# A change to a kernel

A Trainium2 kernel in raw Bass. Each change is traced through the code before it is run; then its result is given, and at the end why.

## The inputs

From the reference program:

~~~python
kernel_name = 'mk_xattn_ffn_d2_seqx_r8_9e6200'
~~~

The reference program's inputs, by name, type and shape:

~~~text
x: float32 [16, 256, 128]
ctx_512: float32 [16, 64, 64]
L0_xattn_Wk: float32 [128, 128]
L0_xattn_bk: float32 [128]
L0_xattn_Wq: float32 [128, 128]
L0_xattn_bq: float32 [128]
L0_xattn_Wv: float32 [128, 128]
L0_xattn_bv: float32 [128]
L0_xattn_Wck: float32 [64, 128]
L0_xattn_bck: float32 [128]
L0_xattn_Wcq: float32 [128, 128]
L0_xattn_bcq: float32 [128]
L0_xattn_Wcv: float32 [64, 128]
L0_xattn_bcv: float32 [128]
L0_xattn_Wp: float32 [128, 128]
L0_xattn_bp: float32 [128]
L0_ffn_w1_w: float32 [512, 128]
L0_ffn_w1_s: float32 [512]
L0_ffn_w2_w: float32 [512, 128]
L0_ffn_w2_s: float32 [512]
L0_ffn_h1_w: float32 [512, 512]
L0_ffn_h1_s: float32 [512]
L0_ffn_h2_w: float32 [512, 512]
L0_ffn_h2_s: float32 [512]
L0_ffn_w3_w: float32 [128, 512]
L0_ffn_w3_s: float32 [128]
L1_xattn_ln1_g: float32 [128]
L1_xattn_ln1_b: float32 [128]
L1_xattn_ln2_g: float32 [128]
L1_xattn_ln2_b: float32 [128]
L1_xattn_a1_wq: float32 [16, 128, 32]
L1_xattn_a1_wk: float32 [16, 128, 32]
L1_xattn_a1_wv: float32 [16, 128, 32]
L1_xattn_a1_li1_w: float32 [512, 128]
L1_xattn_a1_li1_b: float32 [128]
L1_xattn_a1_lnx_g: float32 [128]
L1_xattn_a1_lnx_b: float32 [128]
L1_xattn_a1_lny_g: float32 [128]
L1_xattn_a1_lny_b: float32 [128]
L1_xattn_a1_ln3_g: float32 [128]
L1_xattn_a1_ln3_b: float32 [128]
L1_xattn_a1_li2_w: float32 [128, 512]
L1_xattn_a1_li2_b: float32 [512]
L1_xattn_a1_li3_w: float32 [512, 128]
L1_xattn_a1_li3_b: float32 [128]
L1_xattn_a2_wq: float32 [16, 128, 32]
L1_xattn_a2_wk: float32 [16, 64, 32]
L1_xattn_a2_wv: float32 [16, 64, 32]
L1_xattn_a2_li1_w: float32 [512, 128]
L1_xattn_a2_li1_b: float32 [128]
L1_xattn_a2_lnx_g: float32 [128]
L1_xattn_a2_lnx_b: float32 [128]
L1_xattn_a2_lny_g: float32 [64]
L1_xattn_a2_lny_b: float32 [64]
L1_xattn_a2_ln3_g: float32 [128]
L1_xattn_a2_ln3_b: float32 [128]
L1_xattn_a2_li2_w: float32 [128, 512]
L1_xattn_a2_li2_b: float32 [512]
L1_xattn_a2_li3_w: float32 [512, 128]
L1_xattn_a2_li3_b: float32 [128]
L1_ffn_gate_w: float32 [8, 128]
L1_ffn_gate_b: float32 [8]
L1_ffn_w1: float32 [8, 128, 512]
L1_ffn_b1: float32 [8, 512]
L1_ffn_w2: float32 [8, 512, 128]
L1_ffn_b2: float32 [8, 128]
~~~

## The kernel

This version passes the check below. Parts that the changes do not touch are left out, as marked.

~~~python
from collections import namedtuple
from contextlib import ExitStack, contextmanager
import numpy as np
import concourse.bass as bass
from concourse import mybir
from concourse.alu_op_type import AluOpType as ALU
F32 = mybir.dt.float32
F16 = mybir.dt.float16
BF16 = mybir.dt.bfloat16
U32 = mybir.dt.uint32
I32 = mybir.dt.int32
ACT = mybir.ActivationFunctionType
X = mybir.AxisListType.X
P = 128
B, T, C, CC, TC = 16, 256, 128, 64, 64
# ... lines 16 to 20 left out
EPS = 1e-5
# ... lines 22 to 27 left out
class Prog:
    def __init__(self, nc, ctx, io):
        self.nc, self.ctx, self.io = nc, ctx, io
        self.turn, self.old = 0, []
    def sb(self, name, shape, dt=F32, ctx=None):
        return (ctx or self.ctx).enter_context(self.nc.sbuf_tensor(name, shape, dt))
    def sem(self, name):
        return self.nc.alloc_semaphore(name)
# ... lines 36 to 42 left out
        before = self.nc.snapshot_sems()
# ... lines 44 to 51 left out
def spread(pieces, start, end, slots):
    return [int((start + (end - start) * k / pieces) * slots) for k in range(pieces)]
def at(places, slot):
    return [k for k, s in enumerate(places) if s == slot]
# ... lines 56 to 61 left out
def constants(pr):
    nc = pr.nc
    pr.ident = pr.sb("ident", [P, P])
# ... lines 65 to 71 stand in the diff
    for m in (pr.ident, pr.ident16, pr.identb):
        nc.gpsimd.memset(m[:, :], 0.0).then_inc(s, 1)
    nc.gpsimd.memset(pr.hide_later[:, :, :], 0.0).then_inc(s, 1)
    nc.gpsimd.memset(pr.pow_half[:, :], -0.5).then_inc(s, 1)
# ... lines 76 to 78 left out
    for m in (pr.ident, pr.ident16, pr.identb):
# ... lines 80 to 84 left out
    pr.first = pr.sb("first", [P, 8])
# ... lines 86 to 90 left out
class LayerNorm:
    def __init__(self, pr, name, tiles, mem, twice=False, add=False, old=None):
        self.nc, self.tiles, self.twice, self.add = pr.nc, tiles, twice, add
        if old:
            self.stat, self.mv, self.tmp, self.rstd = old.stat, old.mv, old.tmp, old.rstd
        else:
            self.stat = pr.sb(name + "_stat", [P, tiles, 6], F32, mem)
            self.mv = pr.sb(name + "_mv", [P, tiles, 2], F32, mem)
            self.tmp = pr.sb(name + "_tmp", [P, 3, tiles], F32, mem)
            self.rstd = pr.sb(name + "_rstd", [P, tiles], F32, mem)
        self.pow_half, self.pow_one = pr.pow_half, pr.pow_one
        self.stats_done, self.aggr_done = pr.sem(name + "_stats"), pr.sem(name + "_aggr")
        self.var_ready, self.rstd_ready = pr.sem(name + "_var"), pr.sem(name + "_rstd")
        if twice:
            self.pow_done = pr.sem(name + "_pow")
    def vector_stats(self, n, src, rows=P):
        v, tiles = self.nc.vector, self.tiles
        mv = self.mv[0:rows]
        for t in range(tiles):
            inst = v.bn_stats(self.stat[0:rows, t, :], src[:, t, :])
        inst.then_inc(self.stats_done, 1)
        v.wait_ge(self.stats_done, n + 1)
        for t in range(tiles):
            inst = v.bn_aggr(mv[:, t, :], self.stat[0:rows, t, :])
        inst.then_inc(self.aggr_done, 1)
        if self.add:
            return
        v.wait_ge(self.aggr_done, n + 1)
        v.tensor_scalar(self.tmp[0:rows, 0, :], mv[:, :, 1], EPS, None, ALU.add).then_inc(self.var_ready, 1)
    def gpsimd_rstd(self, n, rows=P):
        g = self.nc.gpsimd
        mv, tmp, r = self.mv[0:rows], self.tmp[0:rows], self.rstd[0:rows, :]
        half, minus = self.pow_half[0:rows, 0:self.tiles], self.pow_one[0:rows, 0:self.tiles]
        if self.add:
            g.wait_ge(self.aggr_done, n + 1)
            g.tensor_scalar(tmp[:, 0, :], mv[:, :, 1], EPS, None, ALU.add).then_inc(self.var_ready, 1)
        g.wait_ge(self.var_ready, n + 1)
        if not self.twice:
            g.tensor_tensor(r, tmp[:, 0, :], half, ALU.pow).then_inc(self.rstd_ready, 1)
            return
        g.tensor_tensor(tmp[:, 1, :], tmp[:, 0, :], minus, ALU.pow)
        g.tensor_tensor(r, tmp[:, 0, :], half, ALU.pow).then_inc(self.pow_done, 1)
        g.wait_ge(self.pow_done, 4 * n + 1)
        g.tensor_tensor(tmp[:, 2, :], mv[:, :, 1], tmp[:, 1, :], ALU.mult).then_inc(self.pow_done, 1)
        g.wait_ge(self.pow_done, 4 * n + 2)
        g.tensor_scalar(tmp[:, 2, :], tmp[:, 2, :], EPS, None, ALU.add).then_inc(self.pow_done, 1)
        g.wait_ge(self.pow_done, 4 * n + 3)
        g.tensor_tensor(tmp[:, 1, :], tmp[:, 2, :], half, ALU.pow).then_inc(self.pow_done, 1)
        g.wait_ge(self.pow_done, 4 * n + 4)
        g.tensor_tensor(r, r, tmp[:, 1, :], ALU.mult).then_inc(self.rstd_ready, 1)
    def vector_normalise(self, n, out, src, rows=P):
        v = self.nc.vector
        v.wait_ge(self.rstd_ready, n + 1)
        for t in range(self.tiles):
# ... lines 145 to 150 stand in the diff
        self.sem = pr.sem(tag + "_w")
    def add(self, name, shape, *pairs):
        m = self.tiles[name] = self.pr.sb(f"{self.tag}_w_{name}", shape, F32, self.mem)
        self.loads += [(m[...] if part is None else part(m), source) for part, source in pairs]
    def start(self, engine=None):
        for to, source in self.loads:
# ... lines 157 to 160 left out
    def arrived(self, engine):
        engine.wait_ge(self.sem, 16 * len(self.loads))
    def __getitem__(self, name):
        return self.tiles[name]
class Ring:
    def __init__(self, size):
        self.size, self.uses, self.place, self.drain = size, [], {}, {}
        self.drained = {"a": 0, "v": 0}
    def add(self, use, engine):
# ... lines 170 to 172 left out
        self.drain[use] = engine, self.drained[engine]
    def slot(self, use):
        return self.place[use] % self.size
    def full(self, use):
        return self.place[use] + 1
# ... lines 178 to 180 left out
def l0_attention(pr, mem, ffn, meanwhile):
    nc, io, psum = pr.nc, pr.io, pr.psum
    D, G, W = 8, 4, 32
    NM = 3 * D
    HIDE = 30000.0
    SCALE = 1.0 / float(np.sqrt(D))
    U, M, NV = 10, 8, 5
# ... lines 188 to 215 left out
    zT = [pr.sb(f"a_zT{i}", [P, T], F32, mem) for i in range(2)]
    ctx2 = [pr.sb(f"a_ctx2{i}", [CC, P], F32, mem) for i in range(2)]
# ... lines 218 to 221 left out
    QT = [pr.sb(f"a_QT{i}", [P, 2, G, T], F16, mem) for i in range(3)]
    KT = [pr.sb(f"a_KT{i}", [P, G, T], F16, mem) for i in range(3)]
# ... lines 224 to 237 left out
    z_ready, ctx_ready, high, khigh, low = (pr.sem("a_" + x) for x in ("z", "ctx", "high", "khigh", "low"))
    pro_full, pro_a, pro_v = (pr.sem("a_pro_" + x) for x in ("full", "a", "v"))
# ... lines 240 to 247 left out
    def batches(n, u, slots):
        pairs = [(part, *divmod(U * n + u - slot, U)) for part, slot in slots.items()]
        return [(part, batch) for part, batch, rest in pairs if rest == 0 and 0 <= batch < B]
# ... lines 251 to 254 left out
    ring = Ring(2)
# ... lines 256 to 263 left out
    rows = lambda j: slice(W * j, W * j + W)
# ... lines 265 to 271 left out
        engine, count = ring.drain[use]
# ... lines 273 to 278 left out
        bank = bank_of(use)
# ... lines 280 to 285 left out
        elif kind in ("qk0", "qk1"):
# ... lines 287 to 292 left out
        elif kind in ("ck", "cv"):
# ... lines 294 to 300 left out
        elif kind in ("q0", "q1"):
# ... lines 302 to 521 left out
        bank = bank_of(use)
# ... lines 523 to 588 left out
        bank = bank_of(use)
# ... lines 590 to 593 left out
        elif kind in ("q0", "q1"):
# ... lines 595 to 617 left out
    def scalar_scores(n, u):
# ... lines 619 to 624 left out
        nc.scalar.activation(prob[unit % 5][:, :, 0:width], psum[:, first:first + 2, 0:width], ACT.Exp,
                             scale=SCALE).then_inc(exp_done, 1)
# ... lines 627 to 642 left out
    def gpsimd_context(n):
        if n >= 2:
            nc.gpsimd.wait_ge(pro_full, ring.full(("cv", n - 2)))
        nc.gpsimd.wait_ge(pr.ctxT_in, 16)
        nc.gpsimd.tensor_copy(ctx2[n % 2][:, :].rearrange("c (a t) -> c a t", a=2),
                              pr.ctxT[:, n:n + 1, :].to_broadcast([CC, 2, TC])).then_inc(ctx_ready, 1)
# ... lines 649 to 693 left out
    for slot in (tensor_slot, vector_slot, scalar_slot, gpsimd_slot):
# ... lines 695 to 699 left out
class FirstFfn:
    def __init__(self, pr, mem):
        self.nc, self.io, self.x = pr.nc, pr.io, pr.x
        w = self.w = Weights(pr, mem, "f")
        for name in ("w1_s", "w2_s", "h1_s", "h2_s"):
            w.add(name, [P, K4], (None, pr.io["L0_ffn_" + name]))
        w.add("w3_s", [P, C], (None, pr.io["L0_ffn_w3_s"].partition_broadcast(P)))
        self.start = w.start
        self.shapes = {"w1_w": [P, HID], "w2_w": [P, HID], "h1_w": [P, K4, HID], "h2_w": [P, K4, HID], "w3_w": [P, K4, C]}
        self.parts = {x: [pr.sb(f"f_{x}{half}", shape, F16, mem) for half in "hl"] for x, shape in self.shapes.items()}
        self.z = [pr.sb(f"f_z{i}", [P, 4, C], F32, mem) for i in range(2)]
        self.ln = LayerNorm(pr, "f_ln", 4, mem)
        self.high, self.low, self.z_ready, self.pro_full = (
            pr.sem("f_" + x) for x in ("high", "low", "z", "pro_full"))
        self.pieces = [("w1_w", None), ("w2_w", None), *(("h1_w", k) for k in range(K4)),
                       *(("h2_w", k) for k in range(K4)), ("w3_w", None)]
    def stage(self, mem):
        self.w.mem = mem
# ... lines 718 to 721 left out
    def gpsimd_split(self, i):
# ... lines 723 to 725 left out
        whole, high, low = (m[...] if k is None else m[:, k, :] for m in (self.w[name], *self.parts[name]))
# ... lines 727 to 729 left out
    def vector_normed(self, n, k):
        tokens = self.x[:, 4 * n:4 * n + 4, :]
        if k == 0:
            self.ln.vector_stats(n, tokens)
        else:
            if n >= 2:
                self.nc.vector.wait_ge(self.pro_full, n - 1)
            self.ln.vector_normalise(n, self.z[n % 2], tokens).then_inc(self.z_ready, 1)
def l0_ffn(pr, mem, early, before, after, meanwhile):
    nc, psum = pr.nc, pr.psum
    w, parts, z, ln, z_ready, pro_full = early.w, early.parts, early.z, early.ln, early.z_ready, early.pro_full
    w.arrived(nc.scalar), w.arrived(nc.vector)
    nc.tensor.wait_ge(early.low, len(early.pieces))
    def pair(name, shape):
        return [pr.sb(f"f_{name}{x}", shape, F16, mem) for x in "hl"]
    spare = [pr.xo[:, 4 * i:4 * i + 4, :].rearrange("p t c -> p (t c)") for i in range(7)]
    gate, whole, zT, res = spare[0:2], spare[2:4], [], pr.xo[:, 24:28, :]
    for m in spare[4:6]:
        halves = m.bitcast(F16)
        zT.append([halves[:, 0:N4], halves[:, N4:2 * N4]])
# ... lines 750 to 753 left out
    full, act_done, gated, low_done = (pr.sem("f_" + x) for x in ("full", "act", "gated", "lows"))
    y_full, y_out, added = (pr.sem("f_" + x) for x in ("y_full", "y_out", "added"))
    NB = TILES // 4
    SLOTS = 16
    LAST = SLOTS - 2
# ... lines 759 to 764 stand in the diff
        return s if after.FIRST <= s <= LAST else None
    def last_slot(n, slot):
# ... lines 767 to 772 left out
        ring = (0, 1, 4) if n == NB - 1 else (0, 1, 2, 3)
        return psum[:, ring[u % len(ring)], :]
    def tensor_product(n, u):
        p, bank = n % 2, bank_of(n, u)
# ... lines 777 to 796 left out
        (wh, wl), (xh, xl) = parts[("h1_w", "h2_w")[layer]], hT[layer]
# ... lines 798 to 805 left out
        bank = psum[:, 4, :]
# ... lines 807 to 816 left out
        bank = psum[:, 6, :]
# ... lines 818 to 822 left out
        (wh, wl), (xh, xl) = parts["w3_w"], hlast
        to = slice(t * P, t * P + P)
# ... lines 825 to 848 left out
        bank = bank_of(n, 2 * m + 1)
# ... lines 850 to 864 left out
    def vector_closing(n):
        tokens = pr.x[:, 4 * n:4 * n + 4, :]
# ... lines 867 to 873 left out
    def vector_program():
        for n in range(-1, NB + 1):
            for slot in range(SLOTS):
# ... lines 877 to 891 left out
                if 0 <= n - 1 and 4 in at(LAST_CLOSE if n == NB else CLOSE, slot):
                    vector_closing(n - 1)
                if 0 <= n + 1 < NB and slot in PRO:
                    nc.vector.wait_ge(zT_high, n + 2)
                    nc.vector.tensor_tensor(zT[(n + 1) % 2][1], psum[:, 4, :], zT[(n + 1) % 2][0],
                                            ALU.subtract).then_inc(zT_low, 1)
                if last_slot(n, slot) is not None:
                    before.vector_slot(last_slot(n, slot))
# ... lines 900 to 905 stand in the diff
        nc.scalar.wait_ge(full, 16 * n + 2 * m + 1)
        if m >= 2:
            nc.scalar.wait_ge(gated, 4 * n + m - 1)
        nc.scalar.activation(gate[m % 2], bank_of(n, 2 * m), ACT.Silu, scale=w["w1_s"][:, m:m + 1]).then_inc(act_done, 1)
    def scalar_high(n, m):
        nc.scalar.wait_ge(gated, 4 * n + m + 1)
        nc.scalar.activation(hT[0][0][:, m, :], whole[m % 2], ACT.Copy).then_inc(act_done, 1)
    def scalar_next(n, u):
        m, bank, out = u % 4, bank_of(n, u), outputs(u, n)
        scale = w[("h1_s", "h2_s")[u // 4 - 2]][:, m:m + 1]
        nc.scalar.wait_ge(full, 16 * n + u + 1)
        nc.scalar.wait_ge(low_done, 12 * n + u - 5)
        nc.scalar.activation(whole[m % 2], bank, ACT.Gelu, scale=scale)
        nc.scalar.activation(out[0][:, m, :], bank, ACT.Gelu, scale=scale).then_inc(act_done, 1)
    def scalar_program():
        for n in range(-1, NB + 1):
            for slot in range(SLOTS):
# ... lines 923 to 928 left out
                if n + 1 < NB and slot in PRO:
                    nc.scalar.wait_ge(pro_full, n + 2)
                    nc.scalar.activation(zT[(n + 1) % 2][0], psum[:, 4, :], ACT.Copy).then_inc(zT_high, 1)
# ... lines 932 to 935 left out
    def gpsimd_program():
        for s in range(before.tail, before.LAST + 1):
            before.gpsimd_slot(s)
        nc.gpsimd.wait_ge(before.av_done, before.values)
        for n in range(2, NB):
# ... lines 941 to 946 stand in the diff
    meanwhile()
    tensor_program()
# ... lines 949 to 951 left out
def mha_weights(pr, mem, tag, pre, norm):
    w = Weights(pr, mem, tag)
    ck = C if pre == "a1" else CC
    q = lambda x: pr.io[f"L1_xattn_{x}"]
    for name, rows in (("wq", C), ("wk", ck), ("wv", ck)):
        w.add(name, [rows, HID], (None, q(f"{pre}_{name}")))
    w.add("li1", [P, K4, C], (None, q(pre + "_li1_w")))
    for name, source, rows in (("gx", "lnx_g", C), ("bx", "lnx_b", C), ("gy", "lny_g", ck), ("by", "lny_b", ck)):
# ... lines 960 to 972 left out
def mha_ffn(pr, mem, tag, w, dst, tiles, old, before, meanwhile, after=None, routing=None):
# ... lines 974 to 977 left out
    zT = [tiles[2], pr.sb(tag + "_zT1", [P, N4], F32, mem)]
# ... lines 979 to 981 left out
    z_ready, pro_full, zT_ready = (pr.sem(f"{tag}_{x}") for x in ("z", "pro_full", "zT"))
    full, act_done, y_full, y_out, added = (pr.sem(f"{tag}_{x}") for x in ("full", "act", "y_full", "y_out", "added"))
    if routing:
        added, routing.before = routing.added, before
# ... lines 986 to 990 left out
        after.tokens_done, after.banks_free, after.banks_free_at, after.done = added, act_done, 4 * NB, -2
# ... lines 992 to 1033 left out
        bank, to = psum[:, 4, :], slice(t * P, t * P + P)
# ... lines 1035 to 1047 left out
    def vector_closing(n):
        tokens = dst[:, 4 * n:4 * n + 4, :]
# ... lines 1050 to 1060 left out
    def vector_normed(n, k):
        tokens = src[:, 4 * n:4 * n + 4, :]
# ... lines 1063 to 1070 left out
        for slot in slots:
# ... lines 1072 to 1107 left out
    def scalar_hidden(n, m):
# ... lines 1109 to 1111 left out
        nc.scalar.activation(hT[n % 2][:, m, :], psum[:, (4 * n + m) % 3, :], ACT.Gelu,
                             bias=w["b2"][:, m:m + 1]).then_inc(act_done, 1)
# ... lines 1114 to 1171 left out
class SelfAttention:
    U, G, D = 8, 4, 32
# ... lines 1174 to 1177 left out
    SOONER, FIRST_SLOT = 19, {"z": -19, "q0": -15, "k0": -15}
# ... lines 1179 to 1182 left out
    units, values = U * B, G * B
    OUTS = 1
    SCALE = float(D) ** -0.5
    def __init__(self, pr, mem, tag, w):
        self.pr, self.nc, self.w, self.tag = pr, pr.nc, w, tag
        G, H2 = self.G, range(3)
        sb = lambda name, shape, dt=F32: pr.sb(f"{tag}_{name}", shape, dt, mem)
        self.z = [sb(f"z{i}", [P, 2, C]) for i in range(2)]
        self.zi = sb("zi", [P, 2, C])
        self.zT = [sb("zTx", [P, T]), sb("zTy", [P, T])]
        self.zTh = [sb("zTxh", [P, T], F16), sb("zTyh", [P, T], F16)]
        self.zTl = [sb("zTxl", [P, T], F16), sb("zTyl", [P, T], F16)]
        self.halves = {x: [sb(f"{x}{half}", [P, HID], F16) for half in "hl"] for x in ("wq", "wk", "wv")}
        self.QT = [[sb(f"QT{half}{i}", [P, G, T], F16) for half in "hl"] for i in H2]
        self.KT = [[sb(f"KT{half}{i}", [P, G, T], F16) for half in "hl"] for i in H2]
        self.V = [sb(f"V{i}", [P, 2, HID]) for i in H2]
        self.nm = sb("nm", [P, 2, P], F16)
        self.group_row = sb("group_row", [P, G, P], F16)
        self.group_col = sb("group_col", [P, G, self.D])
        self.group = sb("group", [P, G])
        self.ln_in = LayerNorm(pr, tag + "_lni", 2, mem, twice=True)
        self.ln_x = LayerNorm(pr, tag + "_lnx", 2, mem)
        sem = lambda name: pr.sem(f"{tag}_{name}")
        self.split_high, self.split_low, self.z_there = sem("split_high"), sem("split_low"), sem("z_there")
        self.u_done, self.u_ready, self.z_ready, self.z_low = sem("u_done"), sem("u_ready"), sem("z"), sem("z_low")
        self.pro_full, self.pro_a, self.pro_v, self.high = sem("pro_full"), sem("pro_a"), sem("pro_v"), sem("high")
        self.max_full, self.max_done = sem("max_full"), sem("max")
        self.st_full, self.exp_done, self.sel_done = sem("st_full"), sem("exp"), sem("sel")
        self.sums_done, self.av_done, self.num_out = sem("sums_done"), sem("av"), sem("num")
        self.sums_out = sem("sums_out")
        self.rden_done, self.rb_there, self.oT_ready = sem("rden"), sem("rb"), sem("oT")
        self.biased, self.xo_done, self.x_done = sem("biased"), sem("xo_done"), sem("x_done")
        self.prepared = sem("prepared")
        self.ring, self.highs = Ring(2), {}
        for s in range(self.FIRST, self.LAST + 1):
            for use in self.parts(s, self.SLOT):
                self.ring.add(use, "v" if use[0][0] in "qk" else "a")
                if use[0][0] in "qk":
                    self.highs[use] = len(self.highs) + 1
# ... lines 1222 to 1224 left out
        sb = lambda name, shape, dt=F32: self.pr.sb(f"{self.tag}_{name}", shape, dt, mem)
# ... lines 1226 to 1242 left out
    def tokens(self, m, n):
        return m[:, 2 * n:2 * n + 2, :]
# ... lines 1245 to 1247 left out
        v, G, done = self.nc.vector, self.G, self.prepared
# ... lines 1249 to 1258 left out
        high, low = self.halves[x]
# ... lines 1260 to 1265 left out
        engine, count = self.ring.drain[use]
# ... lines 1267 to 1271 left out
        t, (part, n) = self.nc.tensor, use
        kind, bank = part[0], self.bank_of(use)
# ... lines 1274 to 1280 left out
        elif kind in "qk":
# ... lines 1282 to 1393 left out
        v, un = self.nc.vector, self.tokens(self.pr.u, n)
# ... lines 1395 to 1417 left out
    def vector_low(self, use):
        (kind, k), n = use[0], use[1]
        high, low = (self.QT if kind == "q" else self.KT)[n % 3]
# ... lines 1421 to 1452 left out
        for part, n in self.parts(s, self.VECTOR):
# ... lines 1454 to 1462 left out
        a, (part, n), bank = self.nc.scalar, use, self.bank_of(use)
# ... lines 1464 to 1473 left out
        elif part[0] in "qk":
# ... lines 1475 to 1484 left out
    def scalar_scores(self, unit):
# ... lines 1486 to 1490 left out
        a.activation(self.prob[unit % 4][:, :, :], self.pr.psum[:, first:first + 2, :], ACT.Exp,
                     scale=self.SCALE).then_inc(self.exp_done, 1)
# ... lines 1493 to 1506 left out
        for half, n in self.parts(s, {0: 6, 1: 10}):
# ... lines 1508 to 1542 left out
    def gpsimd_output(self, n):
        g, un = self.nc.gpsimd, self.tokens(self.pr.u, n)
# ... lines 1545 to 1551 left out
        for part, n in self.parts(s, {"in": -28, "unnormed": -24, "x": -21, "biased": 20, "output": 23}):
# ... lines 1553 to 1571 left out
    def run(self):
# ... lines 1573 to 1576 left out
        for s in range(self.done + 1, self.tail):
            self.scalar_slot(s)
        for s in range(self.done + 1, self.tail_gpsimd):
# ... lines 1580 to 1583 left out
class CrossAttention:
    U, G, D = 8, 4, 32
    SLOT = {"v": -7, "z": -13, "nm": -3, "o": 21, "k": -10, "q0": -9, "q1": -9}
    COPIED = {**SLOT, "v": -6}
# ... lines 1588 to 1594 stand in the diff
    RSTDS = {8 * B - 9: [0], 8 * B - 7: [1]}
    units, values = 2 * B, 2 * B
    OUTS = 1
    SCALE = float(D) ** -0.5
    def kept(pr, mem, tag):
        sb = lambda name, shape, dt: pr.sb(f"{tag}_{name}", shape, dt, mem)
        return sb("oT1", [P, K4, T], F32), sb("ones", [P, P], F16), sb("offset_high", [P, C], F16), sb("offset", [P, C], F16)
    def __init__(self, pr, mem, tag, w, tiles, kept):
        self.pr, self.nc, self.w, self.tag = pr, pr.nc, w, tag
        G, H2 = self.G, range(2)
# ... lines 1605 to 1614 stand in the diff
        self.V = [sb(f"V{i}", [P, H // 2, self.D]) for i in H2]
        self.nm = sb("nm", [P, 2, P], F16)
        self.nmT = [sb(f"nmT{i}", [P, T], F16) for i in H2]
        self.prob = [sb(f"prob{i}", [P, 2, 2 * T]) for i in range(3)]
        *self.num, self.rb, first = tiles
        second, self.ones, self.offset_high, self.offset = kept
        self.oT = [first, second]
# ... lines 1622 to 1633 stand in the diff
        self.offset_made, self.offset_there = sem("offset_made"), sem("offset_there")
        self.xo_done, self.more_done, self.x_done = sem("xo_done"), sem("more_done"), sem("x_done")
        self.ring, self.highs = Ring(2), {}
# ... lines 1637 to 1641 left out
    def parts(self, s, slots):
        last = self.U * (B - 1)
        pairs = [(part, *divmod(s - slot, self.U)) for part, slot in slots.items()]
        return [(part, batch) for part, batch, rest in pairs
# ... lines 1646 to 1652 stand in the diff
        return m[:, 2 * n:2 * n + 2, :]
    def row2(self, name):
# ... lines 1655 to 1657 left out
            return [0]
        return [n for _, n in self.parts(s, {0: self.MAXIMA}) if n]
# ... lines 1660 to 1666 stand in the diff
                        ALU.add).then_inc(done, 1)
        v.wait_ge(done, 2)
        for e in range(2):
            for a in range(2):
                for h in range(2):
                    half = self.chosen[TC * a:TC * a + TC, e, h, :].rearrange("p (k r) -> p k r", r=8)
                    v.memset(half[:, :, 4 * e + 2 * a + h], 1.0)
        v.tensor_copy(self.group_row[:, :, :], self.group[:, :].unsqueeze(2).to_broadcast([P, G, TC])).then_inc(done, 1)
    def gpsimd_split(self, i):
        g, x = self.nc.gpsimd, ("wq", "wk", "wv")[i]
        high, low = self.halves[x]
        if i == 0:
            self.w.arrived(g)
            self.gpsimd_offset()
        rows = slice(0, P if x == "wq" else CC)
        g.tensor_copy(high[rows, :], self.w[x][:, :]).then_inc(self.split_high, 1)
        g.wait_ge(self.split_high, i + 1)
        g.tensor_tensor(low[rows, :], self.w[x][:, :], high[rows, :], ALU.subtract).then_inc(self.split_low, 1)
    def gpsimd_offset(self):
        g, made, there = self.nc.gpsimd, self.offset_made, self.offset_there
        g.memset(self.ones[:, :], 1.0).then_inc(made, 1)
# ... lines 1688 to 1693 stand in the diff
        g.wait_ge(there, 2)
    def tensor_drained(self, use):
        engine, count = self.ring.drain[use]
        if engine == "a":
            self.nc.tensor.wait_ge(self.pro_a, count)
        else:
            self.nc.tensor.wait_ge(self.pro_v, count)
    def tensor_projection(self, use):
        t, (part, n) = self.nc.tensor, use
        bank = self.bank_of(use)
        zT, cT = self.zT, self.cT
# ... lines 1705 to 1726 stand in the diff
                g = 2 * int(part[1]) + i
                to, cols = bank[:, i * T:i * T + T], slice(g * P, g * P + P)
                t.matmul(to, wh[:, cols], zT[1][:, :], start=(i == 0), stop=False, skip_group_check=True)
                t.matmul(to, wl[:, cols], zT[1][:, :], start=False, stop=False, skip_group_check=True)
                inst = t.matmul(to, wh[:, cols], zT[2][:, :], start=False, stop=True, skip_group_check=True)
        elif part == "v":
            for (x, y) in ((1, 0), (1, 1), (2, 0)):
# ... lines 1734 to 1740 stand in the diff
            for i in range(2):
                inst = t.transpose(bank.bitcast(F16)[:, i * P:i * P + P], self.nm[:, i, :], self.pr.ident16[:, :])
        else:
# ... lines 1744 to 1746 left out
            for i in range(2):
                t.matmul(bank[:, i * P:i * P + P], self.ones[:, :], self.offset[:, :], start=(i == 0), stop=False,
# ... lines 1749 to 1753 left out
        inst.then_inc(self.pro_full, 1)
# ... lines 1755 to 1774 left out
        to = lambda i, j: self.pr.psum[TC * (j % 2):TC * (j % 2) + TC, 2 * e + j // 2, i * T:i * T + T]
# ... lines 1776 to 1817 left out
    def tensor_slot(self, s):
# ... lines 1819 to 1822 left out
        for e, n in self.parts(s, self.VALUES):
            self.tensor_values(n, e)
# ... lines 1825 to 1831 stand in the diff
            self.ln_in.vector_stats(n, un)
        elif k == 1:
# ... lines 1834 to 1850 stand in the diff
        v.wait_ge(self.max_full, n + 1)
        if n:
            v.wait_ge(self.pro_full, self.ring.full(("nm", n - 1)))
# ... lines 1854 to 1857 left out
    def vector_low(self, use):
        part, n = use
        if part == "k":
            (high, low), bank = (m[:, :, :].rearrange("p g t -> p (g t)") for m in self.KT[n % 2]), self.bank_of(use)[:, 0:T]
# ... lines 1862 to 1864 left out
        self.nc.vector.wait_ge(self.high, self.highs[use])
        self.nc.vector.tensor_tensor(low, bank, high, ALU.subtract).then_inc(self.pro_v, 1)
    def output(self, v, n):
        out = self.tokens(self.pr.xo, n)
        v.wait_ge(self.pro_a, self.ring.drain[("o", n)][1])
        v.tensor_tensor(out, self.res[:, :, :], self.tokens(self.pr.u, n), ALU.add).then_inc(self.xo_done, 1)
# ... lines 1871 to 1877 left out
    def vector_scaled(self, n):
# ... lines 1879 to 1881 left out
        if n >= 2:
            v.wait_ge(self.pro_full, self.ring.full(("o", n - 2)))
        v.tensor_tensor(self.oT[n % 2][:, :, :], self.num[n % 2][:, :, :], self.rb[:, :, :], ALU.mult).then_inc(self.oT_ready, 1)
    def vector_slot(self, s):
# ... lines 1886 to 1897 left out
        for k, n in self.parts(s, self.NORMED) + ([(0, 0)] if s == self.FIRST else []):
            self.vector_normed(n, k)
    def scalar_projection(self, use):
        a, (part, n), bank = self.nc.scalar, use, self.bank_of(use)
        a.wait_ge(self.pro_full, self.ring.full(use))
# ... lines 1903 to 1913 stand in the diff
        elif part[0] == "q":
            k = int(part[1])
            a.activation(self.QT[n % 2][0][:, 2 * k:2 * k + 2, :].rearrange("p g t -> p (g t)"), bank,
                         ACT.Copy).then_inc(self.high, 1)
        elif part == "v":
            a.activation(self.V[n % 2][:, :, :].rearrange("p i d -> p (i d)"), bank[:, 0:T], ACT.Copy).then_inc(self.pro_a, 1)
        elif part == "nm":
            a.activation(self.nmT[n % 2][:, :], bank.bitcast(F16)[:, 0:T], ACT.Copy).then_inc(self.pro_a, 1)
        else:
            if n:
                a.wait_ge(self.xo_done, n)
            a.activation(self.res[:, :, :].rearrange("p t c -> p (t c)"), bank[:, 0:T], ACT.Copy).then_inc(self.pro_a, 1)
    def scalar_scores(self, n, e):
# ... lines 1927 to 1930 left out
        a.activation(self.prob[unit % 3][:, :, :], self.pr.psum[:, 2 * e:2 * e + 2, :], ACT.Exp,
                     scale=self.SCALE).then_inc(self.exp_done, 1)
# ... lines 1933 to 1946 left out
    def gpsimd_unnormed(self, n):
        g, zi = self.nc.gpsimd, self.zi[:, :, :]
        g.wait_ge(self.u_done, 2 * n + 1)
        g.tensor_tensor(zi, zi, self.row2("g"), ALU.mult).then_inc(self.u_done, 1)
        g.wait_ge(self.u_done, 2 * n + 2)
        g.tensor_tensor(self.tokens(self.pr.u, n), zi, self.row2("b"), ALU.add).then_inc(self.u_ready, 1)
# ... lines 1953 to 1963 stand in the diff
            self.output(g, n)
        g.wait_ge(self.xo_done, n + 1)
        if n:
            g.wait_ge(self.x_done, n)
        g.tensor_tensor(self.more[:, :, :], self.tokens(self.pr.u, n), self.tokens(self.pr.xo, n), ALU.add).then_inc(self.more_done, 1)
# ... lines 1969 to 1974 stand in the diff
            self.ln_in.gpsimd_rstd(n)
        for _, n in self.parts(s, {0: -23}):
            self.gpsimd_unnormed(n)
        for _, n in self.parts(s, {"output": self.OUTPUT}):
# ... lines 1979 to 1985 stand in the diff
            y.wait_ge(self.rden_done, n + 1)
# ... lines 1987 to 1992 left out
    def run(self):
        for s in range(self.done + 1, self.tail):
            self.tensor_slot(s)
        for s in range(self.done + 1, self.tail_vector):
# ... lines 1997 to 2006 left out
    pr.tokens_in = nc.dram_tensor("expert_in", [E * CAP + TILES * P, ROW], F32).ap()
    pr.empty = pr.sb("empty", [P, CT, ROW])
    spare = pr.sb("spare", [P, CT], I32)
    pr.spare, pr.empty_made, pr.cleared = spare, pr.sem("empty_made"), pr.sem("cleared")
def by_tile(rows, first, tiles=CT):
    return rows[first:first + tiles * P, :].rearrange("(t p) c -> p t c", p=P)
def clear_rows(pr):
    g, made = pr.nc.gpsimd, pr.empty_made
# ... lines 2015 to 2021 left out
class Gate:
    def __init__(self, pr, mem):
        self.pr, self.nc = pr, pr.nc
        sb = lambda name, dt=F32: pr.sb("gate_" + name, [P, E], dt, mem)
        self.w, self.b, self.high, self.rows = sb("w"), sb("b"), sb("high", F16), sb("rows", F16)
        self.loaded, self.cleared, self.split, self.ready = (pr.sem("gate_" + x) for x in ("loaded", "cleared", "split", "ready"))
# ... lines 2028 to 2041 left out
class Routing:
    def __init__(self, pr, mem, dst, gate):
        self.gate = gate
        self.pr, self.nc, self.dst = pr, pr.nc, dst.rearrange("b (t p) c -> p (b t) c", p=P)
        self.out_rows = dst.rearrange("b t c -> (b t) c")
        io, sb, sem = pr.io, lambda name, shape, dt=F32: pr.sb("m_" + name, shape, dt, mem), lambda x: pr.sem("m_" + x)
        self.w1 = [sb(f"w1_{i}", [P, HID]) for i in range(3)]
        self.w2 = [sb(f"w2_{i}", [P, K4, C]) for i in range(2)]
        self.b1 = [sb(f"b1_{i}", [P, K4]) for i in range(3)]
        self.b2 = [sb(f"b2_{i}", [P, C]) for i in range(2)]
        self.all_ones = sb("all_ones", [P, P], F16)
        self.iota_i, self.iota_e = sb("iota_i", [P, 4, E], I32), sb("iota_e", [P, 4, E])
        self.token_i, self.token, self.own = sb("token_i", [P, TILES], I32), sb("token", [P, TILES]), sb("own", [P, TILES])
        self.earlier = sb("earlier", [P, P], F16)
        self.send = [sb(f"send{i}", [P, 4, ROW]) for i in range(3)]
        self.zT = sb("zT", [P, N4])
        self.pick, self.count, self.hot = sb("pick", [P, 4, E]), sb("count", [P, 4, E]), sb("hot", [P, 4, E], F16)
        self.top, self.idx, self.place, self.row = (sb(x, [P, 4]) for x in ("top", "idx", "place", "row"))
        self.carry, self.sum = [sb(f"carry{i}", [P, E], F16) for i in range(2)], sb("sum", [P, E])
        self.row_u = [sb(f"row_u{i}", [P, 4], U32) for i in range(3)]
        self.ln = LayerNorm(pr, "m_ln", 4, mem)
        self.first_in, self.second_in = sem("first_in"), sem("second_in")
        self.made, self.counted = sem("made"), sem("counted")
        self.added, self.z_ready, self.zT_full, self.zT_out, self.scored = (
            sem(x) for x in ("added", "z", "zT_full", "zT_out", "scored"))
        self.logits_read, self.route, self.place_full, self.masked, self.row_ready = (
            sem(x) for x in ("logits_read", "route", "place_full", "masked", "row_ready"))
        self.there = [sem(f"there{i}") for i in range(3)]
        self.x_stored = [sem(f"x_stored{i}") for i in range(3)]
    def part(self, n, first, size):
        return self.send[n % 3][:, :, first:first + size]
    def tokens(self, n):
        return self.part(n, C, C)
# ... lines 2075 to 2088 left out
    def sync_second(self, n):
# ... lines 2090 to 2093 left out
        bias = self.by_expert("b2", n).partition_broadcast(P).rearrange("q e c -> q (e c)")
# ... lines 2095 to 2100 left out
    def gpsimd_prepare(self):
        g, made = self.nc.gpsimd, self.made
# ... lines 2103 to 2188 left out
        t, bank = self.nc.tensor, self.pr.psum[:, 7, :]
# ... lines 2190 to 2199 left out
        t, bank, hot = self.nc.tensor, self.pr.psum[:, 6, :], self.hot
# ... lines 2201 to 2216 left out
def experts(pr, mem, r):
# ... lines 2218 to 2221 left out
    xTh, xTl = ([pr.sb(f"m_xT{x}{i}", [P, CAP], F16, mem) for i in range(2)] for x in "hl")
# ... lines 2223 to 2269 left out
    def tensor_hidden(n, m):
# ... lines 2271 to 2276 left out
        cols = slice(m * P, m * P + P)
# ... lines 2278 to 2315 left out
    def vector_turn(n):
        high, low = xTh[n % 2], xTl[n % 2]
# ... lines 2318 to 2371 left out
    def scalar_turn(n):
        high = xTh[n % 2]
# ... lines 2374 to 2411 left out
def program(nc, io, out, per):
    with ExitStack() as ctx:
# ... lines 2414 to 2419 left out
        pr.ctxT_in, pr.ctx2_in = pr.sem("ctxT_in"), pr.sem("ctx2_in")
# ... lines 2421 to 2423 left out
        def others(f, b):
# ... lines 2425 to 2428 left out
            for a in range(2):
                nc.sync.dma_start(pr.ctx2[TC * a:TC * a + TC, :, :], io["ctx"]).then_inc(pr.ctx2_in, 16)
        x_piece(nc.sync, 0)
        constants(pr)
        expert_rows(pr)
# ... lines 2434 to 2439 stand in the diff
                pr.old += nc.allocated_since(known)
            pr.u = pr.sb("u_sb", [P, TILES, C], F32, b_outer)
            pr.xo = pr.sb("xo_sb", [P, TILES, C], F32, b_outer)
            bf = mha_ffn_weights(pr, b_outer, "bf", "a1")
# ... lines 2444 to 2502 left out
def kernel(**inputs):
# ... lines 2504 to 2507 left out
    for _ in range(2):
        nc = bacc.Bacc("TRN2", target_bir_lowering=False, num_devices=1)
        io = {k: nc.dram_tensor(f"in_{k}_dram", v.shape, mybir.dt.from_np(v.dtype), kind="ExternalInput").ap()
# ... lines 2511 to 2515 left out
~~~

## The check

Each version is built for the chip and then run in the instruction-level simulator with its race detector on. The run must end, and the outputs must be finite and agree with the reference within bounds. A version can fail by a data race, a semaphore race, a deadlock, NaN or inf, wrong values, a read of memory that it has not written, or a refusal by the build. The simulator fills memory that was never written with NaN and refuses most reads of bytes that still belong to an earlier tile.

## Change 1, to the kernel above

~~~diff
--- before.py
+++ after.py
@@ -65,7 +65,7 @@
     pr.ident16 = pr.sb("ident16", [P, P], F16)
     pr.identb = pr.sb("identb", [P, P], BF16)
     pr.hide_later = pr.sb("hide_later", [P, 4, P], BF16)
-    pr.pow_half = pr.sb("pow_half", [P, 8])
+    pr.pow_half = pr.sb("pow_half", [P, B])
     pr.pow_one = pr.sb("pow_one", [P, 8])
     pr.ones = pr.sb("ones", [P, P])
     s = pr.ctx.enter_context(nc.semaphore("const"))
@@ -145,6 +145,40 @@
             inst = v.tensor_scalar(out[:, t, :], src[:, t, :], self.mv[0:rows, t, 0:1],
                                    self.rstd[0:rows, t:t + 1], ALU.subtract, ALU.mult)
         return inst
+class ContextNorm:
+    PIECE = 4
+    def __init__(self, pr, mem):
+        self.pr, self.nc = pr, pr.nc
+        self.stat, self.mv = pr.sb("ctx_stat", [P, B, 6], F32, mem), pr.sb("ctx_mv", [P, B, 2], F32, mem)
+        self.var, self.rstd = pr.sb("ctx_var", [P, B], F32, mem), pr.sb("ctx_rstd", [P, B], F32, mem)
+        self.stats_done, self.aggr_done = pr.sem("ctx_stats"), pr.sem("ctx_aggr")
+        self.var_ready, self.rstd_ready, self.done = pr.sem("ctx_var"), pr.sem("ctx_rstd"), pr.sem("ctx_normed")
+    def batches(self, piece):
+        return range(self.PIECE * piece, self.PIECE * piece + self.PIECE)
+    def vector_stats(self, piece):
+        v = self.nc.vector
+        if piece == 0:
+            v.wait_ge(self.pr.ctx2_in, 32)
+        for n in self.batches(piece):
+            inst = v.bn_stats(self.stat[:, n, :], self.pr.ctx2[:, n, :])
+        inst.then_inc(self.stats_done, 1)
+        v.wait_ge(self.stats_done, piece + 1)
+        for n in self.batches(piece):
+            inst = v.bn_aggr(self.mv[:, n, :], self.stat[:, n, :])
+        inst.then_inc(self.aggr_done, 1)
+    def gpsimd_rstd(self):
+        g = self.nc.gpsimd
+        g.wait_ge(self.aggr_done, B // self.PIECE)
+        g.tensor_scalar(self.var[:, :], self.mv[:, :, 1], EPS, None, ALU.add).then_inc(self.var_ready, 1)
+        g.wait_ge(self.var_ready, 1)
+        g.tensor_tensor(self.rstd[:, :], self.var[:, :], self.pr.pow_half[:, 0:B], ALU.pow).then_inc(self.rstd_ready, 1)
+    def vector_normalise(self, piece):
+        v = self.nc.vector
+        v.wait_ge(self.rstd_ready, 1)
+        for n in self.batches(piece):
+            inst = v.tensor_scalar(self.pr.ctx2[:, n, :], self.pr.ctx2[:, n, :], self.mv[:, n, 0:1], self.rstd[:, n:n + 1],
+                                   ALU.subtract, ALU.mult)
+        inst.then_inc(self.done, 1)
 class Weights:
     def __init__(self, pr, mem, tag):
         self.pr, self.mem, self.tag, self.tiles, self.loads = pr, mem, tag, {}, []
@@ -759,6 +793,8 @@
     CLOSE, LAST_CLOSE = (3, 3, 7, 7, 8), (1, 1, 1, 1, 1)
     PRO = spread(1, 0.7, 1.0, SLOTS)
     NORM, AFTER_LOW = (10, 13), (NB - 2, 7)
+    CONTEXT_STATS = {(2, 9): 0, (2, 11): 1, (2, 14): 2, (3, 9): 3}
+    CONTEXT_NORMED = {(4, 9): 0, (4, 11): 1, (4, 14): 2, (5, 9): 3}
     after.tokens_done, after.sums_free, after.done = added, y_out, LAST
     def next_slot(n, slot):
         s = SLOTS * (n - NB) + slot - 1
@@ -900,6 +936,10 @@
                 if 2 <= n + 2 < NB:
                     for k in at(NORM, slot):
                         early.vector_normed(n + 2, k)
+                if (n, slot) in CONTEXT_STATS:
+                    pr.context.vector_stats(CONTEXT_STATS[n, slot])
+                if (n, slot) in CONTEXT_NORMED:
+                    pr.context.vector_normalise(CONTEXT_NORMED[n, slot])
                 if next_slot(n, slot) is not None and (n, slot) not in ((NB - 1, SLOTS - 1), AFTER_LOW):
                     after.vector_slot(next_slot(n, slot))
     def scalar_gate(n, m):
@@ -941,6 +981,8 @@
             ln.gpsimd_rstd(n)
             if n < 5:
                 after.gpsimd_split(n - 2)
+            if n == 5:
+                pr.context.gpsimd_rstd()
         for s in range(after.FIRST, LAST + 1):
             after.gpsimd_slot(s)
     nc.sync.wait_ge(before.x_done, B)
@@ -1588,7 +1630,8 @@
     SCORES, VALUES, MAXIMA, FIRST_MAXIMA = {0: 0, 1: 1}, {0: 2, 1: 4}, -5, -4
     BANKS = (4, 5)
     OUTPUT, SCALED, LAST_SLOT, FIRST_SLOT = 22, 12, {"o": 14, "scaled": 11, "output": 16}, {"nm": -1}
-    NORMED, RSTD = {0: -33, 1: -26, 2: -19, 3: -19, 4: -15}, -32
+    NORMED, RSTD = {0: -33, 1: -26, 3: -18, 4: -15}, -32
+    CONTEXT, PER = {0: -24, 1: -22}, B // 2
     FIRST, LAST = -29, 8 * (B - 1) + 16
     tail, steps, tail_vector, tail_gpsimd = 8 * B - 2, 8 * B - 1, 8 * B - 11, 8 * B - 9
     NORMS = {8 * B - 11: [(0, 0)], 8 * B - 9: [(0, 1)], 8 * B - 8: [(1, 0)], 8 * B - 4: [(1, 1)]}
@@ -1605,10 +1648,9 @@
         sb = lambda name, shape, dt=F32: pr.sb(f"{tag}_{name}", shape, dt, mem)
         self.rden, self.res, self.more = sb("rden", [P, P]), sb("res", [P, 2, C]), sb("more", [P, 2, C])
         self.z = [sb(f"z{i}", [P, 2, C]) for i in H2]
-        self.zc = [sb(f"zc{i}", [P, 1, CC]) for i in H2]
         self.zi = sb("zi", [P, 2, C])
-        self.zT, self.cT = ([sb(f"{x}T{k}", [P, cols], F32 if k == "w" else F16) for k in "whl"]
-                            for x, cols in (("z", T), ("c", P)))
+        self.zT = [sb(f"zT{k}", [P, T], F32 if k == "w" else F16) for k in "whl"]
+        self.cT = [sb("cTw", [CC, self.PER, TC])] + [sb(f"cT{k}", [P, B, TC], F16) for k in "hl"]
         self.halves = {x: [sb(f"{x}{half}", [P, HID], F16) for half in "hl"] for x in ("wq", "wk", "wv")}
         self.QT = [[sb(f"QT{half}{i}", [P, G, T], F16) for half in "hl"] for i in H2]
         self.KT = [[sb(f"KT{half}{i}", [P, G, TC], F16) for half in "hl"] for i in H2]
@@ -1622,12 +1664,12 @@
         self.group_row = sb("group_row", [P, G, TC], F16)
         self.chosen = sb("chosen", [P, 2, 2, self.D])
         self.group = sb("group", [P, G])
-        self.ln_in, self.ln_x, self.ln_c = (LayerNorm(pr, f"{tag}_ln{x}", tiles, mem, add=True)
-                                            for x, tiles in (("i", 2), ("x", 2), ("c", 1)))
+        self.ln_in, self.ln_x = (LayerNorm(pr, f"{tag}_ln{x}", 2, mem, add=True) for x in "ix")
         sem = lambda name: pr.sem(f"{tag}_{name}")
         self.split_high, self.split_low, self.prepared = sem("split_high"), sem("split_low"), sem("prepared")
         self.u_done, self.u_ready, self.z_ready, self.z_low = sem("u_done"), sem("u_ready"), sem("z"), sem("z_low")
         self.pro_full, self.pro_a, self.pro_v, self.high = sem("pro_full"), sem("pro_a"), sem("pro_v"), sem("high")
+        self.c_low = sem("c_low")
         self.max_full, self.max_done = sem("max_full"), sem("max")
         self.st_full, self.exp_done, self.av_done, self.num_out = sem("st_full"), sem("exp"), sem("av"), sem("num")
         self.rden_done, self.rb_there, self.oT_ready = sem("rden"), sem("rb"), sem("oT")
@@ -1646,7 +1688,8 @@
                 if rest == 0 and 0 <= batch < B and (batch < B - 1 or part not in self.LAST_SLOT)
                 and (batch or part not in self.FIRST_SLOT)] + [
             (part, B - 1) for part in slots if part in self.LAST_SLOT and s == last + self.LAST_SLOT[part]] + [
-            (part, 0) for part in slots if part in self.FIRST_SLOT and s == self.FIRST_SLOT[part]]
+            (part, 0) for part in slots if part in self.FIRST_SLOT and s == self.FIRST_SLOT[part]] + [
+            ("c", half) for half in self.CONTEXT if "z" in slots and s == self.CONTEXT[half]]
     def bank_of(self, use):
         return self.pr.psum[:, (6, 7)[self.ring.slot(use)], :]
     def tokens(self, m, n):
@@ -1660,7 +1703,7 @@
     def vector_prepare(self):
         v, G, done, low = self.nc.vector, self.G, self.prepared, slice(CC, P)
         v.memset(self.nm[:, :, :], 0.0)
-        for m in (*self.cT[1:3], *self.halves["wk"], *self.halves["wv"]):
+        for m in (*self.halves["wk"], *self.halves["wv"]):
             v.memset(m[low, :], 0.0)
         v.memset(self.chosen[...], 0.0).then_inc(done, 1)
         v.tensor_reduce(self.group[:, :], self.pr.ident[:, :].rearrange("p (j r) -> p r j", r=32)[:, 0:G, :], X,
@@ -1688,6 +1731,9 @@
         g.memset(self.offset[:, :], 0.0).then_inc(made, 1)
         g.tensor_copy(self.offset_high[:, :], self.w["li1_b"][:, :]).then_inc(made, 1)
         g.wait_ge(made, 3)
+        for m in self.cT[1:3]:
+            g.memset(m[CC:P, :, :], 0.0).then_inc(made, 1)
+        g.wait_ge(made, 5)
         g.tensor_copy(self.offset[0:1, :], self.offset_high[0:1, :]).then_inc(there, 1)
         g.tensor_tensor(self.offset[32:33, :], self.w["li1_b"][32:33, :], self.offset_high[32:33, :],
                         ALU.subtract).then_inc(there, 1)
@@ -1705,22 +1751,28 @@
         if self.ring.before(use):
             self.tensor_drained(self.ring.before(use))
         if part == "z":
-            t.wait_ge(self.z_ready, 2 * (n + 1))
+            t.wait_ge(self.z_ready, n + 1)
             for i in range(2):
-                t.transpose(bank[:, i * P:i * P + P], self.z[n % 2][:, i, :], self.pr.ident[:, :])
-            inst = t.transpose(bank[0:CC, T:T + P], self.zc[n % 2][:, 0, :], self.pr.ident[:, :])
+                inst = t.transpose(bank[:, i * P:i * P + P], self.z[n % 2][:, i, :], self.pr.ident[:, :])
+        elif part == "c":
+            if n == 0:
+                t.wait_ge(self.pr.context.done, B // self.pr.context.PIECE)
+            for i in range(self.PER):
+                inst = t.transpose(bank[0:CC, i * TC:i * TC + TC], self.pr.ctx2[0:TC, n * self.PER + i, :],
+                                   self.pr.ident[0:TC, 0:TC])
         elif part == "k":
             (wh, wl) = self.halves["wk"]
             self.tensor_drained(("z", n))
             if n == 0:
                 t.wait_ge(self.split_low, 3)
                 t.wait_ge(self.prepared, 3)
+                t.wait_ge(self.c_low, 2)
             t.wait_ge(self.z_low, n + 1)
             for g in range(self.G):
                 to, cols = bank[:, g * TC:g * TC + TC], slice(g * P, g * P + P)
-                t.matmul(to, wh[:, cols], cT[1][:, 0:TC], start=(g == 0), stop=False, skip_group_check=True)
-                t.matmul(to, wl[:, cols], cT[1][:, 0:TC], start=False, stop=False, skip_group_check=True)
-                inst = t.matmul(to, wh[:, cols], cT[2][:, 0:TC], start=False, stop=True, skip_group_check=True)
+                t.matmul(to, wh[:, cols], cT[1][:, n, :], start=(g == 0), stop=False, skip_group_check=True)
+                t.matmul(to, wl[:, cols], cT[1][:, n, :], start=False, stop=False, skip_group_check=True)
+                inst = t.matmul(to, wh[:, cols], cT[2][:, n, :], start=False, stop=True, skip_group_check=True)
         elif part[0] == "q":
             (wh, wl) = self.halves["wq"]
             for i in range(2):
@@ -1734,7 +1786,7 @@
                 for a in range(2):
                     half = slice(TC * a, TC * a + TC)
                     values = self.halves["wv"][y][:, :].rearrange("p (i a d) -> p i a d", a=2, d=self.D)[:, :, a, :]
-                    inst = t.matmul(bank[half, 0:T], cT[x][:, half], values, start=(x == 1 and y == 0), stop=(x == 2),
+                    inst = t.matmul(bank[half, 0:T], cT[x][:, n, :], values, start=(x == 1 and y == 0), stop=(x == 2),
                                     skip_group_check=True)
         elif part == "nm":
             t.wait_ge(self.max_done, 2 * (n + 1))
@@ -1825,7 +1877,7 @@
         for use in self.parts(s, self.SLOT):
             self.tensor_projection(use)
     def vector_normed(self, n, k):
-        v, un, ctx = self.nc.vector, self.tokens(self.pr.u, n), self.pr.ctx2[:, n:n + 1, :]
+        v, un = self.nc.vector, self.tokens(self.pr.u, n)
         if k == 0:
             if self.FIRST + self.U * n <= self.done:
                 v.wait_ge(self.tokens_done, n // 2 + 1)
@@ -1834,17 +1886,12 @@
             if n:
                 v.wait_ge(self.u_ready, n)
             self.ln_in.vector_normalise(n, self.zi, un).then_inc(self.u_done, 1)
-        elif k == 2:
-            if n == 0:
-                v.wait_ge(self.pr.ctx2_in, 32)
-            self.ln_c.vector_stats(n, ctx)
         elif k == 3:
             v.wait_ge(self.u_ready, n + 1)
             self.ln_x.vector_stats(n, un)
         else:
             if n >= 2:
                 v.wait_ge(self.pro_full, self.ring.full(("z", n - 2)))
-            self.ln_c.vector_normalise(n, self.zc[n % 2], ctx).then_inc(self.z_ready, 1)
             self.ln_x.vector_normalise(n, self.z[n % 2], un).then_inc(self.z_ready, 1)
     def vector_max(self, n):
         v = self.nc.vector
@@ -1903,11 +1950,17 @@
         if part == "z":
             if n:
                 a.wait_ge(self.z_low, n)
-                a.wait_ge(self.pro_full, self.ring.full(("v", n - 1)))
-            for tiles, rows, cols, gain, offset in ((self.cT, CC, slice(T, T + P), "gy", "by"), (self.zT, P, slice(0, T), "gx", "bx")):
-                for to in tiles[0:2]:
-                    inst = a.activation(to[0:rows, :], bank[0:rows, cols], ACT.Identity, bias=self.w[offset][:, :],
-                                        scale=self.w[gain][:, :])
+            for to in self.zT[0:2]:
+                inst = a.activation(to[:, :], bank[:, 0:T], ACT.Identity, bias=self.w["bx"][:, :], scale=self.w["gx"][:, :])
+            inst.then_inc(self.pro_a, 1)
+        elif part == "c":
+            if n == 0:
+                self.w.arrived(a)
+            else:
+                a.wait_ge(self.c_low, n)
+            for to in (self.cT[0][:, :, :], self.cT[1][0:CC, n * self.PER:n * self.PER + self.PER, :]):
+                inst = a.activation(to.rearrange("c n t -> c (n t)"), bank[0:CC, :], ACT.Identity, bias=self.w["by"][:, :],
+                                    scale=self.w["gy"][:, :])
             inst.then_inc(self.pro_a, 1)
         elif part == "k":
             a.activation(self.KT[n % 2][0][:, :, :].rearrange("p g t -> p (g t)"), bank[:, 0:T], ACT.Copy).then_inc(self.high, 1)
@@ -1953,11 +2006,13 @@
     def gpsimd_low(self, n):
         g = self.nc.gpsimd
         g.wait_ge(self.pro_a, self.ring.drain[("z", n)][1])
-        if n:
-            g.wait_ge(self.pro_full, self.ring.full(("v", n - 1)))
-        for (whole, high, low), rows in ((self.cT, slice(0, CC)), (self.zT, slice(0, P))):
-            inst = g.tensor_tensor(low[rows, :], whole[rows, :], high[rows, :], ALU.subtract)
-        inst.then_inc(self.z_low, 1)
+        whole, high, low = self.zT
+        g.tensor_tensor(low[:, :], whole[:, :], high[:, :], ALU.subtract).then_inc(self.z_low, 1)
+    def gpsimd_context(self, n):
+        g, (whole, high, low) = self.nc.gpsimd, self.cT
+        batches = slice(n * self.PER, n * self.PER + self.PER)
+        g.wait_ge(self.pro_a, self.ring.drain[("c", n)][1])
+        g.tensor_tensor(low[0:CC, batches, :], whole[:, :, :], high[0:CC, batches, :], ALU.subtract).then_inc(self.c_low, 1)
     def gpsimd_output(self, n):
         g, x = self.nc.gpsimd, self.tokens(self.pr.x, n)
         if n < B - 1:
@@ -1969,6 +2024,8 @@
         g.wait_ge(self.more_done, n + 1)
         g.tensor_tensor(x, x, self.more[:, :, :], ALU.add).then_inc(self.x_done, 1)
     def gpsimd_slot(self, s):
+        for n in at(tuple(self.CONTEXT.values()), s):
+            self.gpsimd_context(n)
         for _, n in self.parts(s, {0: -13}):
             self.gpsimd_low(n)
         for _, n in self.parts(s, {0: self.RSTD}) + ([(0, 0)] if s == self.FIRST + 1 else []):
@@ -1979,7 +2036,6 @@
             self.gpsimd_output(n)
         for _, n in self.parts(s, {0: -17}):
             self.ln_x.gpsimd_rstd(n)
-            self.ln_c.gpsimd_rstd(n)
     def sync_program(self):
         y = self.nc.sync
         for n in range(B):
@@ -2434,6 +2490,7 @@
         with pr.phase() as b_outer:
             b = mha_weights(pr, b_outer, "b", "a1", "ln1")
             f = FirstFfn(pr, b_outer)
+            pr.context = ContextNorm(pr, b_outer)
             with ExitStack() as mem:
                 known = nc.snapshot_sems()
                 a_tail = l0_attention(pr, mem, f, lambda: others(f, b))
~~~

### Trace

1. Hunks in order.
- `pow_half` grows from 8 to B = 16 columns.
- New `ContextNorm`: tiles stat, mv, var, rstd; five semaphores; in-place writes of `pr.ctx2`.
- `l0_ffn`: the `CONTEXT_STATS` and `CONTEXT_NORMED` tables.
- `vector_program`: the calls that use those tables.
- `gpsimd_program`: the rstd call at n == 5.
- `CrossAttention`: key 2 leaves `NORMED`, key 3 moves from -19 to -18, and `CONTEXT` = {0: -24, 1: -22}, PER = 8 are added.
- `zc` and `ln_c` go. cT becomes [64,8,64] F32 plus two [128,16,64] F16. `c_low` is added.
- `parts` emits ("c", half).
- The low-row memsets of cT move from VectorE to `gpsimd_offset`.
- Tensor: z waits n+1, the new c transposes, and the k and v operands.
- Vector, scalar and gpsimd bodies follow, with several waits removed.
- `pr.context` is built in `b_outer`.

2. Are the `pow_half` columns written? `memset(pr.pow_half[:, :], -0.5)` covers the full tile, so `[:, 0:B]` is filled. `LayerNorm` takes only `0:self.tiles`.

3. Statistics. (2,9) runs piece 0 after `wait_ge(ctx2_in, 32)`, which matches two DMAs of 16. Batches 0..3 go through bn_stats, stats_done becomes 1, then bn_aggr runs and aggr_done becomes 1. (2,11) and (2,14) raise both to 2 and 3, and (3,9) to 4 with batches 12..15. The last of four instructions on the in-order VectorE queue carries the increment, and a wait separates stats from aggr.

4. Can the gpsimd call at n == 5 deadlock with VectorE? GpSimd first runs `ln.gpsimd_rstd(5)`, fed by `vector_normed(5, 0)` at (3,10). It then waits aggr_done >= 4, reached at (3,9). Both precede (4,9), where VectorE waits rstd_ready. The later `ln.gpsimd_rstd(6)` needs (4,10), after (4,9), and GpSimd has already issued the context power by then. The add-to-pow dependency has `wait_ge(self.var_ready, 1)`. No cycle.

5. In-place normalise: source and destination are the same AP, and mv and rstd are both F32 scalars. bn_stats reads of ctx2 finished before rstd_ready, through stats_done, aggr_done and var_ready. `done` reaches 4 at (5,9). Another printed reader of ctx2 would see normalised data. The only printed one was the removed key 2; layer 0 uses `pr.ctxT` and its own `a_ctx2`. Readers in omitted lines cannot be checked.

6. Lifetime. `pr.context` belongs to `b_outer` and is allocated before `known`, so `allocated_since(known)` does not list its semaphores. `pr.u` and `pr.xo`, which `CrossAttention` uses, are also in `b_outer`, so `context.done` should still stand at slot -24.

7. Ring. Slots -24 and -22 precede z of batch 0 at -13, so c0 is place 0 (bank 6), c1 place 1 (bank 7), z0 place 2 (bank 6). The shift is even, so parity stays. `SLOT` and `COPIED` both hold "z", so tensor and scalar both see c. Integer-keyed tables do not. The `ring.add` call of this class is left out; the same call in `SelfAttention` sends anything not in "qk" to "a", which fits c.

8. Banks 6 and 7 are now first written at -24 and -22, after a wait on only an old semaphore. Can an earlier reader still be there? The readers were in the attention tail. TensorE has since waited on FFN activations (`act_done`) and z data (`z_ready`) that ScalarE and VectorE issued after that tail, and each of those queues is FIFO. The mha_ffn lines showing exact banks are left out; the printed ones name bank 4 and `% 3`.

9. c transposes: `ctx2[0:64, 8n+i, :]` is [64 tokens, 64 channels], identity 64x64, output `bank[0:64, 64i:64i+64]`, F32. Eight fill 512 columns, one 2 KiB bank. Each may clear the written bits of the bank, but only bits are cleared, not data (the Trainium skill, PSUM page), and nothing accumulates there.

10. Scalar c: `bank[0:CC,:]` is [64,512]; both destinations flatten to 512 contiguous elements; gy and by have ck = 64 rows. For n = 1, `a.wait_ge(self.c_low, 1)` protects `cT[0]` from overwrite before GpSimd has read it. `w.arrived(a)` covers gain and bias.

11. GpSimd c: waits pro_a for c0 (count 1), subtracts, c_low = 1; c1 gives 2. GpSimd now blocks at -24 on TensorE and ScalarE at -24. Does either need GpSimd work queued behind? c0 needs only context.done and scalar its weights. VectorE first needs slot -24/-23 results at -18. In the printed `l0_ffn` pattern FFN rstds come before attention slots; mha_ffn's gpsimd order is left out.

12. Low rows of cT. The memsets on partitions 64..127 raise `made` to 4 and 5, and `g.wait_ge(made, 5)` follows the three earlier increments. `split_low` >= 3, awaited by k at n == 0, comes later on GpSimd, so it implies the zeros. Rows 0..63 come from c. k at n == 0 waits c_low 2, and c_low implies the scalar's high parts through pro_a. All K = 128 rows are written.

13. k for batches 0, 7, 15 reads `cT[.][:, n, :]`: 7 lies in half 0 and 15 in half 1, both complete. v uses the same 64 columns for both output halves. The old tile held ctx twice, so the values agree.

14. Removed waits on ("v", n-1) guarded cT and zT. cT is no longer rewritten. zT of batch n-1 is read by q at -17+8n, v sits at -15+8n, and z of n at -13+8n. Scalar waits `ring.full(("z", n))`, and MATMULs complete in program order (the Trainium skill, TensorE page), so those reads are finished. GpSimd's write of `zT[2]` follows through pro_a. Scalar's overwrite of `zT[0]` follows `z_low` n. The removed waits were implied.

15. z_ready now rises once per batch, and tensor waits n+1: 1, 8, 16 for batches 0, 7, 15. Consistent.

16. Key 3 at -18 shares a slot with key 1 of the next batch, and dict order puts (1, n=1) first. It waits u_ready 1 from GpSimd at -23, and `ln_in` rstd of batch 1 from -24. Then (3, 0) waits u_ready 1. u_done goes 1, 2, 3 as before. GpSimd's ln_x rstd at -17 feeds key 4 at -15. No loop.

17. Space: cT grows 1024 to 6144 bytes, zc returns 512, and ContextNorm adds 640 for the whole phase. The total cannot be formed. Semaphores: five plus c_low, less four from `ln_c`; the total is likewise unseen.

18. Weighing: no printed line gives a fault. The riskiest new access is the k matmul over the batch-wide cT, closed by `t.wait_ge(self.c_low, 2)` together with `split_low` 3. What remains is capacity and omitted mha_ffn lines. The forecast is that the version passes.

Verdict before the run: it passes the check (chance of passing: 83 in 100).

### Result

The version passed the check. It also gave the right result on a Trainium2 chip.

## Why change 1 passed

A near version failed with a data race:

~~~text
RaceCondition: Serialization hazard (Pool instruction with Q7 core 4 writing SBUF partitions 64-79 then Pool instruction with Q7 core 0 writing SBUF partitions 64-79): the earlier instruction is Pool instruction #820 and engine Pool is only synchronized with Pool instructions through #816 when the current instruction issues; two Q7 cores both reading, or both writing, the same 16 SBUF partitions at the same time can corrupt data and hang the Pool engine (seen on trn2 hardware). Make the Pool engine wait for the earlier instruction's completion before it issues the current one.
Earlier instruction:
[cut]
~~~

From that version to this one:

~~~diff
--- before.py
+++ after.py
@@ -1731,4 +1731,5 @@
         g.memset(self.offset[:, :], 0.0).then_inc(made, 1)
         g.tensor_copy(self.offset_high[:, :], self.w["li1_b"][:, :]).then_inc(made, 1)
+        g.wait_ge(made, 3)
         for m in self.cT[1:3]:
             g.memset(m[CC:P, :, :], 0.0).then_inc(made, 1)
~~~

The place most easily broken is `gpsimd_offset`. Pool Q7 cores are counted from an operand's start partition. The memset of `self.ones[:, :]`, the memset of `self.offset[:, :]` and the full-height copy to `self.offset_high[:, :]` start at partition 0, so core 4 writes partitions 64-79. The new `g.memset(m[CC:P, :, :], 0.0)` starts at 64, so core 0 writes those same partitions. The tiles differ, but the hazard concerns partitions, not bytes.

`g.wait_ge(made, 3)` stands between the groups. Each of the three instructions increments `made` once, so all have completed before the first new memset issues. `g.wait_ge(made, 5)` then covers both memsets before `gpsimd_split` makes its start-0 copy to `high` over 128 rows.

The near version lacks only the first wait. Its message names core 4 writing 64-79, then core 0 writing 64-79, with Pool synchronized only through #816 while the earlier write is #820. The pair is likely a full-height instruction above and the first `cT` memset; the names are cut. The deciding rule comes from the message. The Trainium skill's GPSIMD page adds that consecutive Pool instructions are not a barrier between Q7 cores.

The trace in hindsight. The forecast was right. Step 12 came nearest: it counts `made` to 4 and 5 and cites `g.wait_ge(made, 5)`, but never maps Q7 cores to start partitions and never uses `g.wait_ge(made, 3)`, the line on which the pass depends. Step 18 named the k matmul as the riskiest access instead. One sentence of step 5 is false: the removed key 2 was not the only printed reader of `ctx2`, since key 4's `self.ln_c.vector_normalise(n, self.zc[n % 2], ctx)` also read it; the diff removes that line too, so the forecast is not affected. Step 8 (earlier readers of banks 6 and 7), step 11 (mha_ffn's gpsimd order), step 7 (the left-out `ring.add` call) and step 17 (space and semaphore totals) rested on left-out lines; the passing build and run settle those for this version, as they do step 5's doubt about other `ctx2` readers.

To carry over. When a memset moves to Pool and starts at a partition other than 0, map Q7 cores from each operand's start partition and check that a completion wait or an explicit drain separates it, on both sides, from Pool instructions whose different cores write the same 16 partitions, even in other tiles.
